# A change to a kernel

A Trainium2 kernel in Tile for eight cores. Each change is traced through the code before it is run; then its result is given, and at the end why.

## The inputs

From the reference program:

~~~python
kernel_name = 'mk_seq_postln_d1_jaxref_r8_88bb48'
~~~

The reference program's inputs, by name, type and shape, before any split over the cores:

~~~text
L0_attn_X: bfloat16 [8, 256, 256]
L0_attn_ln_g: bfloat16 [256]
L0_attn_ln_b: bfloat16 [256]
L0_attn_Wq: bfloat16 [256, 256]
L0_attn_bq: bfloat16 [256]
L0_attn_Wk: bfloat16 [256, 256]
L0_attn_bk: bfloat16 [256]
L0_attn_Wv: bfloat16 [256, 256]
L0_attn_bv: bfloat16 [256]
L0_attn_Wo: bfloat16 [256, 256]
L0_attn_bo: bfloat16 [256]
L0_ffn_gate_w: bfloat16 [64, 256]
L0_ffn_gate_up_proj: bfloat16 [64, 256, 192]
L0_ffn_down_proj: bfloat16 [64, 96, 256]
L0_ffn_shared_gate_w: bfloat16 [192, 256]
L0_ffn_shared_up_w: bfloat16 [192, 256]
L0_ffn_shared_down_w: bfloat16 [256, 192]
~~~

## The kernel

This version passes the check below. Parts that the changes do not touch are left out, as marked.

~~~python
import numpy as np
import ml_dtypes
import concourse.bass as bass
from concourse import mybir
BF = mybir.dt.bfloat16
F32 = mybir.dt.float32
F16 = mybir.dt.float16
F32R = mybir.dt.float32r
ALU = mybir.AluOpType
ACTF = mybir.ActivationFunctionType
AX = mybir.AxisListType
CORES = ("core_a", "core_b", "hbm")
EPS = 1e-5
E, CAP, I = 64, 64, 96
EG = 8
def input_shard_spec():
    return {"L0_attn_X": (CORES, None, None), "L0_ffn_gate_up_proj": (CORES, None, None), "L0_ffn_down_proj": (CORES, None, None)}
def _consts():
    a = np.zeros((128, 520), np.float32)
    p = np.arange(128)[:, None]
    f = np.arange(128)[None, :]
    a[:, 0:128] = p == f
    a[:, 128:256] = 1.0
    a[:, 256:384] = np.where(f > p, -1e30, 0.0)
    a[:, 384:512] = np.where(f < p, -1e30, 0.0)
    q = np.arange(128)
    a[:, 512] = (q // 16) % 2 == 0
    a[:, 513] = (q // 16) % 2 == 1
    a[:, 514:516] = 0.25 * a[:, 512:514]
    a[:, 516] = q % 32 == 16
    a[:, 517] = q % 32 == 0
    c = np.zeros((128, 800), np.float32)
    c[:, 0:512] = np.tile(np.repeat(np.arange(64) + 1, 2), 4)[None, :]
    c[:, 512:640] = p < f
    c[:, 640:768] = (p % 8 == f % 8) & (p // 8 < f // 8)
    c[:, 768] = np.arange(128) // 2 + 1
    c[:, 769] = np.arange(128) % 2 == 0
    c[:, 770] = np.arange(128) % 2 == 1
    c[:8, 776:784] = np.arange(8)[:, None] < np.arange(8)[None, :]
    s = np.zeros((128, 2, 4, 64, 2), np.float32)
    for row in range(128):
        kind, el = (row % 32) // 16, row % 16
        s[row, el // 8, el % 8 // 2, :, el % 2] = -1.0 if kind else 2.0 * (np.arange(64) - 31)
    return tuple(v.astype(ml_dtypes.bfloat16) for v in (a, c, s.reshape(128, 1024)))
def kernel(tc, ins, outs):
    nc = tc.nc
    out = outs[0]
    sp, act, dve, pool, pe = nc.sync, nc.scalar, nc.vector, nc.gpsimd, nc.tensor
    ca, cc_, cs_ = _consts()
    cadram = nc.inline_tensor(ca, name="kca")
    ccdram = nc.inline_tensor(cc_, name="kcc")
    csdram = nc.inline_tensor(cs_, name="kcs")
    from contextlib import ExitStack
    with ExitStack() as st:
        sb = st.enter_context(tc.sbuf_pool(name="sb", bufs=1))
        pst = ExitStack()
        ps = pst.enter_context(tc.psum_pool(name="ps", bufs=1))
        st.enter_context(tc.manual_schedule())
        def T(shape, dt, name, **kw):
            return sb.tile(shape, dt, name=name, **kw)
        def PA(k, name):
            return ps.tile([128, 1024], F32, name=name, tag=f"A{k}")
        def PB(k, name):
            return ps.tile([128, 2, 512], F32, name=name, tag=f"B{k}")
        x = T([128, 2, 256], BF, "x")
        sp.dma_start(out=x[:], in_=ins["L0_attn_X"][0].rearrange("(i p) d -> p i d", p=128))
        ca_ = T([128, 520], BF, "ca")
        act.dma_start(out=ca_[:], in_=cadram[:, :])
        ident, ones, maskneg, maskT = (ca_[:, i * 128:(i + 1) * 128] for i in range(4))
        rows = T([1, 6, 256], BF, "rows")
        W = {n: T([128, 2, 256], F32R, n) for n in ("Wq", "Wk", "Wv", "Wo")}
        def ldrow(q, i, n):
            q.dma_start(out=rows[:, i, :], in_=ins["L0_attn_" + n][:].unsqueeze(0))
        def ldw(n):
            pool.dma_start(out=W[n][:], in_=ins["L0_attn_" + n][:, :].rearrange("(k p) d -> p k d", p=128))
# ... lines 76 to 81 left out
        pid = dve.partition_id()
# ... lines 83 to 85 left out
        ldrow(sp, 2, "bv")
        ldrow(sp, 3, "bo")
        gw = T([64, 256], BF, "gw")
        sp.dma_start(out=gw[:], in_=ins["L0_ffn_gate_w"][:, :])
        cst = T([128, 800], BF, "cst")
        sp.dma_start(out=cst[:], in_=ccdram[:, :])
        iota, U, Lmat = cst[:, 0:512], cst[:, 512:640], cst[:, 640:768]
        sg = T([96, 2, 256], BF, "sg")
        sp.dma_start(out=sg[:], in_=ins["L0_ffn_shared_gate_w"][:, :].rearrange("(k p) d -> p k d", p=96))
        su = T([96, 2, 256], BF, "su")
        sp.dma_start(out=su[:], in_=ins["L0_ffn_shared_up_w"][:, :].rearrange("(k p) d -> p k d", p=96))
        sd = T([128, 2, 192], BF, "sd")
        sp.dma_start(out=sd[:], in_=ins["L0_ffn_shared_down_w"][:, :].rearrange("(k p) d -> p k d", p=128))
        bob = T([128, 256], BF, "bob")
        sp.dma_start(out=bob[:], in_=ins["L0_attn_bo"][:].unsqueeze(0).to_broadcast([128, 256]))
        xb = T([128, 2, 256], F32R, "xb")
        wgu = T([128, 2 * EG * 192 + 32], BF, "wgu")
        for k in range(2):
            sp.dma_start(out=wgu[:, k * EG * 192:(k + 1) * EG * 192].rearrange("p (e f) -> p e f", e=EG),
                         in_=ins["L0_ffn_gate_up_proj"][:, k * 128:(k + 1) * 128, :].rearrange("e p f -> p e f"))
        wdn = T([96, EG, 256], BF, "wdn")
        sp.dma_start(out=wdn[:], in_=ins["L0_ffn_down_proj"][:, :, :].rearrange("e p f -> p e f"))
        xall = [T([128, 8, 256], BF, f"xall{i}") for i in range(2)]
        call = T([8, 64], BF, "call")
        mwall = T([128, 8, 16], BF, "mwall")
        wwall = T([128, 8, 16], BF, "wwall")
        eall = [T([128, 8, 256], BF, f"eall{q}") for q in range(4)]
        fin = [T([128, 8, 256], BF, f"fin{i}") for i in range(2)]
        pw = T([1, 1], F32, "pw")
        pool.memset(pw[:], 1.0)
        mhalf = T([128, 2], F32, "mhalf")
        pool.memset(mhalf[:], -0.5)
        ldw("Wq")
        ldw("Wk")
        ldw("Wv")
        cc = st.enter_context(tc.collective(replica_groups=[list(range(8))], shared_outs=[xall[0][:], xall[1][:], call[:], mwall[:], wwall[:], *(t[:] for t in eall), fin[0][:], fin[1][:]], sems=11))
        sem_x0, sem_x1, sem_c, sem_m, sem_w, *sem_ef = cc.sems
        sem_e, sem_f = sem_ef[:4], sem_ef[4:]
        def warmup(tile, n):
            for _ in range(n):
                pe.matmul(tile, lhsT=warm[:, 0:128], rhs=warm[:], start=True, stop=True)
        def rstd(mv, rs):
            pool.tensor_scalar(out=mv[:, 1::2], in0=mv[:, 1::2], scalar1=EPS, scalar2=None, op0=ALU.add)
            pool.tensor_tensor(out=rs, in0=mv[:, 1::2], in1=mhalf[:, 0:rs.shape[-1]], op=ALU.pow)
        zt = []
        for k in range(2):
            zt.append(PA(k, f"zt{k}"))
        wu = PB(0, "wu")
        warmup(wu[:, 0, 0:256], 16)
        mv1 = T([128, 2, 2], F32, "mv1")
        rs1 = T([128, 2], F32, "rs1")
# ... lines 137 to 142 left out
        idf = T([128, 128], F32R, "idf")
        act.copy(out=idf[:], in_=ident)
# ... lines 145 to 149 left out
        def rowcols(c, i):
            for k in range(2):
                pe.matmul(pc[:, c + k:c + k + 1], lhsT=rows[:, i, k * 128:(k + 1) * 128], rhs=ones[0:1, 0:1], start=True, stop=True)
# ... lines 153 to 173 left out
        csel = T([128, 2, 4, 128], F32R, "csel")
# ... lines 175 to 177 left out
        QT = T([128, 2, 256], F32R, "QT")
        KT = [T([128, 256], F32R, f"KT{g}") for g in range(4)]
        P = [T([128, 4, 384], F16, f"P{g}") for g in range(4)]
# ... lines 181 to 184 left out
        def nxtA(name):
            return PA(next(nA) % 2, name)
        def proj(G):
            pq, pk = PB(0, "pq"), PB(1, "pk")
            for t, n_ in ((pq, "Wq"), (pk, "Wk")):
                for k in range(2):
                    pe.matmul(t[:, 0, 0:256], lhsT=W[n_][:, k, 128 * G:128 * G + 128], rhs=xT[:, k, :], start=(k == 0), stop=(k == 1))
            return pq.rearrange("p a b -> p (a b)"), pk.rearrange("p a b -> p (a b)")
        def evq(pq, G):
            act.activation(out=QT[:, G, :], in_=pq[:, 0:256], func=ACTF.Identity, scale=0.25, bias=biq[:, G:G + 1])
        def evk(pk, G):
            for r in range(2):
                if G == 0:
                    dve.tensor_scalar(out=KT[2 * G + r][:], in0=pk[:, 0:256], scalar1=kcol[:, r:r + 1], scalar2=bik[:, r, G:G + 1], op0=ALU.mult, op1=ALU.add)
                else:
                    act.activation(out=KT[2 * G + r][:], in_=pk[:, 0:256], func=ACTF.Identity, scale=kcol[:, r:r + 1], bias=bik[:, r, G:G + 1])
        def diag(s):
            return s.rearrange("p (a b) -> p a b", b=128)[:, 0::2, :]
        def masks(s, m, stop, fill=0):
            for n in range(fill or 2):
                jj = n % 2
                pe.matmul(diag(s[:, jj * 512:jj * 512 + 384]), lhsT=ident, rhs=m.unsqueeze(1).to_broadcast([128, 2, 128]), start=fill > 0, stop=stop)
        def rows_of(u, jj):
            return slice(64 * (u % 2) + 32 * jj, 64 * (u % 2) + 32 * jj + 32)
        def p1mm(s, u, c):
            g = u // 2
            for jj in range(2):
                r = rows_of(u, jj)
                cs = slice(jj * 512 + 128 * c, jj * 512 + 128 + 256 * c)
                pe.matmul(s[:, cs], lhsT=QT[r, g // 2, c * 128:(c + 1) * 128], rhs=KT[g][r, 0:128 + 128 * c], start=(c == 0), stop=False)
        def p2mm(s, u, c):
            g = u // 2
            for jj in range(2):
                r = rows_of(u, jj)
                cs = slice(jj * 512 + 256 * c, jj * 512 + 256 + 128 * c)
                pe.matmul(s[:, cs], lhsT=KT[g][r, c * 128:(c + 1) * 128], rhs=QT[r, g // 2, 128 * c:256], start=(c == 0), stop=False)
        def heads2(s, lo, hi_):
            return s[:, 0:768].rearrange("p (a b) -> p a b", b=128)[:, lo // 128::4, :] if hi_ - lo == 128 else s[:, 128:896].rearrange("p (a b) -> p a b", b=256)[:, 0::2, :]
        def rowmax(s, u):
            nv = nmp[u][:].rearrange("p i (j c) -> p i j c", j=4)
            j = 2 * (u % 2)
            for i, (lo, hi_) in enumerate(((0, 128), (128, 384))):
                dve.tensor_reduce(out=nv[:, i, j:j + 2, 0:1], in_=heads2(s, lo, hi_), axis=AX.X, op=ALU.max, negate=True)
# ... lines 228 to 230 left out
        sdT = T([96, 2, 256], BF, "sdT")
        WG = T([128, 2, 64], F32R, "WG")
        def spare(s):
            return s.rearrange("p (a b) -> p a b", b=512)[:, :, 384:512]
        def spare_b(s):
            return s.bitcast(BF).rearrange("p (a b) -> p a b", b=1024)[:, :, 768:1024]
        def side_in(h):
            for a in range(2):
                for k in range(2):
                    b = slice(k * 128, (k + 1) * 128)
                    if h == 3:
                        pe.transpose(spare_b(sa[h])[0:96, a, b], sd[:, k, a * 96:(a + 1) * 96], ident)
                    elif h == 4:
                        pe.transpose(spare_b(sa[h])[:, a, b], x[:, k, a * 128:(a + 1) * 128], ident)
                if h in (5, 6):
                    pe.transpose(spare(sa[h])[:, a].bitcast(F32R), W["Wo"][:, a, (h - 5) * 128:(h - 4) * 128], idf[:])
        def side_out(h):
            if h == 3:
                dve.tensor_copy(out=sdT[:], in_=spare_b(sa[h])[0:96])
            elif h == 4:
                for k in range(2):
                    dve.tensor_scalar(out=xbT[:, k, :], in0=spare_b(sa[h])[:, k], scalar1=bocol[:, k:k + 1], scalar2=None, op0=ALU.add)
            elif h in (5, 6):
                dve.tensor_copy(out=WoT[:, h - 5, :].rearrange("p (k d) -> p k d", k=2), in_=spare(sa[h]))
        def passes(first, second, fill=0):
            for u in second:
                sb_[u] = nxtA("s2") if u == 6 else PB(1 - u // 7 if u > 4 else u % 2, "s2").rearrange("p a b -> p (a b)")
# ... lines 258 to 276 left out
        def addmax(u, spare):
            nt = spare[:, 896:1024].bitcast(BF).rearrange("p (i q) -> p i q", i=2)
            for i in range(2):
                pe.transpose(nt[:, i, :], nmp[u][:, i, :], ident)
            r = slice(64 * (u % 2), 64 * (u % 2) + 64)
            act.copy(out=ntS[u][r], in_=nt[r])
        def submax(u):
            ss = sb_[u]
            for c in range(2):
                for jj in range(2):
                    r = rows_of(u, jj)
                    cs = slice(jj * 512 + 256 * c, jj * 512 + 256 + 128 * c)
                    pe.matmul(ss[:, cs], lhsT=ca_[r, 517:518].to_broadcast([32, 128]),
                              rhs=ntS[u][r].rearrange("p i q -> p (i q)")[:, 128 * c:256], start=False, stop=False)
        def expo(u):
            j = 2 * (u % 2)
            act.activation(out=P[u // 2][:, j:j + 2, :], in_=sb_[u].rearrange("p (a b) -> p a b", a=2)[:, :, 0:384], func=ACTF.Exp)
        def vproj():
            pv = PA(1, "pv")
            for i in range(2):
                pvi = pv[:, i * 512:i * 512 + 256]
                for k in range(2):
                    pe.matmul(pvi, lhsT=xT[:, k, i * 128:(i + 1) * 128], rhs=W["Wv"][:, k, :], start=(k == 0), stop=False)
                pe.matmul(pvi, lhsT=ones[0:1, :], rhs=rows[:, 2, :], start=False, stop=True)
            act.copy(out=va[:, :, :, 0:16], in_=pv.rearrange("p (i f) -> p i f", i=2)[:, :, 0:256].rearrange("p i (h d) -> p i h d", d=16))
        def attv(pa, g, i):
            for j in range(4):
                h = 8 * (g // 2) + 2 * j + g % 2
                src = ((0, 0),) if i == 0 else ((1, 0), (2, 1))
                o_ = pa[:, i * 512 + h * 17:i * 512 + h * 17 + 17]
                for n, (c, kt) in enumerate(src):
                    pe.matmul(o_, lhsT=P[g][:, j, c * 128:(c + 1) * 128], rhs=va[:, kt, h, :], start=(n == 0), stop=(n == len(src) - 1))
# ... lines 309 to 316 left out
        dve.bn_aggr(out=gmv[:], in_=gst[:])
        dve.tensor_scalar(out=gwc[:], in0=gw[:], scalar1=gmv[:, 0:1], scalar2=None, op0=ALU.subtract)
        vproj()
        passes([0], [], 2)
# ... lines 321 to 323 left out
        for k in range(2):
            pe.transpose(pk[:, 512 + k * 64:512 + (k + 1) * 64].bitcast(F32R), gwc[:, k * 128:(k + 1) * 128], idf[0:64, 0:64])
        bocol = T([128, 2], F32, "bocol")
        for k in range(2):
            pe.matmul(pk[:, 640 + k:641 + k], lhsT=rows[:, 3, k * 128:(k + 1) * 128], rhs=ones[0:1, 0:1], start=True, stop=True)
        evq(pq, 1)
        passes([2], [], 2)
        addmax(1, pk)
        dve.tensor_copy(out=gT[:].rearrange("p k e -> p (k e)"), in_=pk[:, 512:640])
        dve.tensor_copy(out=bocol[:], in_=pk[:, 640:642])
        evk(pk, 1)
        triB = T([8, 128], BF, "triB")
        dve.tensor_copy(out=triB[:], in_=cst[0:8, bass.ds(pid + 776, 1)].to_broadcast([8, 128]))
        parity = T([128, 2], F32, "parity")
        dve.tensor_copy(out=parity[:], in_=cst[:, 769:771])
        slotid = T([128, 1], F32, "slotid")
        dve.tensor_scalar(out=slotid[:], in0=cst[:, 768:769], scalar1=-32.0, scalar2=None, op0=ALU.add)
        sqb = T([128, 1], F32, "sqb")
        dve.tensor_scalar(out=sqb[:], in0=slotid[:], scalar1=slotid[:], scalar2=-1.0, op0=ALU.mult, op1=ALU.mult)
        dve.tensor_scalar(out=sqb[:], in0=sqb[:], scalar1=1.0, scalar2=None, op0=ALU.add)
        hz = T([96, 8, 64, 2], BF, "hz")
        pool.memset(hz[:], 0.0)
        pool.memset(wgu[:, 2 * EG * 192:], 0.0)
        for i in range(2):
            pool.tensor_tensor(out=xb[:, i, :], in0=x[:, i, :], in1=bob[:], op=ALU.add)
        pool.dma_start(out=csel[:].rearrange("p a b c -> p (a b c)"), in_=csdram[:, :])
        for h in range(3, 8):
            passes([h], [h - 3])
            addmax(h - 1, sb_[h - 3])
            expo(h - 3)
        def attn_v(g):
            for i in range(2):
                attv(pat, g, i)
# ... lines 357 to 371 left out
        wu = PB(1, "wu")
        warmup(wu[:, 0, 0:256], 6)
        attn_v(3)
        av = [T([128, 16, 16], F32R, f"av{i}") for i in range(2)]
        rc = T([128, 2, 16], F32, "rc")
        paa = pat.rearrange("p (i f) -> p i f", i=2)[:, :, 0:272].rearrange("p i (h c) -> p i h c", c=17)
        dve.reciprocal(out=rc[:].unsqueeze(3), in_=paa[:, :, :, 16:17])
        for i in range(2):
            dve.tensor_tensor(out=av[i][:], in0=paa[:, i, :, 0:16], in1=rc[:, i].unsqueeze(2).to_broadcast([128, 16, 16]), op=ALU.mult)
        pst.close()
        ps = st.enter_context(tc.psum_pool(name="ps2", bufs=1, reuse_waits="tile"))
        def P1(tag, name):
            return ps.tile([128, 512], F32, name=name, tag=f"t{tag}")
        tiles = [P1(k, f"first{k}") for k in range(8)]
        aT = [T([128, 2, 128], F32R, f"aT{i}") for i in range(2)]
        ys = [T([128, 256], F32, f"ys{i}") for i in range(2)]
        x1 = T([128, 2, 256], F32R, "x1")
        hi = [T([128, 256], BF, f"hi{i}") for i in range(2)]
        mv2 = [T([128, 2], F32, f"mv2{i}") for i in range(2)]
        rs2 = [T([128, 1], F32, f"rs2{i}") for i in range(2)]
        s62 = T([128, 2, 6], F32, "s62")
        sgT = T([128, 2, 192], BF, "sgT")
        suT = T([128, 2, 192], BF, "suT")
        mx = T([128, 2, 8], F32, "mx")
        nmx = T([128, 2], F32, "nmx")
        msk = T([128, 8, 2, 8], BF, "msk")
        ex = T([128, 2, 64], F32, "ex")
        sm = T([128, 2], F32, "sm")
        mwx = T([128, 8, 2, 8], BF, "mwx")
        po, at, lg = tiles[0:2], tiles[4:6], [t[:, 0:64] for t in tiles[6:8]]
        wtb = tiles[2][:].bitcast(BF)
        flat = "p k t -> p (k t)"
        for i in range(2):
            pe.matmul(po[i][:, 0:256], lhsT=idf[:], rhs=xb[:, i, :], start=True, stop=False)
        for i in range(2):
            for k in range(2):
                pe.matmul(lg[i], lhsT=xbT[:, k, i * 128:(i + 1) * 128], rhs=gT[:, k, :], start=(k == 0), stop=False)
        for i in range(2):
            for k in range(2):
                pe.transpose(at[i][:, k * 128:(k + 1) * 128].bitcast(F32R), av[i][:].rearrange("p h d -> p (h d)")[:, k * 128:(k + 1) * 128], idf[:])
        def fill(n):
            warmup(tiles[3][:, 256:512], n)
        fill(3)
        act.copy(out=aT[0][:].rearrange(flat), in_=at[0][:, 0:256])
# ... lines 416 to 427 left out
        def choose(i):
            dve.tensor_tensor(out=msk[:, :, i, :], in0=lg[i].rearrange(ce, e=8), in1=mx[:, i, 5:6].unsqueeze(2).to_broadcast([128, 8, 8]), op=ALU.is_ge)
        def stats(i):
            dve.bn_aggr(out=mv2[i][:], in_=s62[:, i])
            rstd(mv2[i], rs2[i][:])
        dve.bn_stats(out=s62[:, 0], in_=po[0][:, 0:256])
        dve.max(out=mx[:, 0, :], in_=lg[0])
# ... lines 435 to 440 left out
        for i in range(2):
            act.copy(out=ys[i][:], in_=po[i][:, 0:256])
        act.copy(out=sgT[:].rearrange("p k m -> p (k m)"), in_=wtb[:, 0:384])
        act.copy(out=suT[:].rearrange("p k m -> p (k m)"), in_=wtb[:, 384:768])
        inc_m = cc.remote_dma_broadcast_einops(mwall[:], msk[:].rearrange("p c i e -> p c (i e)"), remote_sem=sem_m, rearrange="R p S f -> S p R f")
        inc_x = [None, None]
        def normed(i):
            dve.tensor_scalar(out=hi[i][:], in0=ys[i][:], scalar1=mv2[i][:, 0:1], scalar2=rs2[i][:], op0=ALU.subtract, op1=ALU.mult)
            inc_x[i] = cc.remote_dma_broadcast_einops(xall[i][:], hi[i][:], remote_sem=(sem_x0, sem_x1)[i], repeat="R p f -> S p R f")
        normed(0)
        fill(1)
        cn = P1(5, "cn")
        for i in range(2):
            pe.matmul(cn[0:1, 0:64], lhsT=ones[:, 0:1], rhs=msk[:, :, i, :], start=(i == 0), stop=(i == 1))
            if i == 0:
                fill(4)
        ppt = P1(4, "pp")
        pp = ppt[:, 0:128].rearrange("p (i e) -> p i e", i=2)
        pe.matmul(pp[:, 0, :], lhsT=U, rhs=msk[:, :, 0, :], start=True, stop=True)
        pe.matmul(pp[:, 1, :], lhsT=U, rhs=msk[:, :, 1, :], start=True, stop=False)
        pe.matmul(pp[:, 1, :], lhsT=ones, rhs=msk[:, :, 0, :], start=False, stop=True)
        cnt = T([1, 64], BF, "cnt")
        dve.tensor_copy(out=cnt[:], in_=cn[0:1, 0:64])
        inc_c = cc.remote_dma_broadcast_einops(call[:], cnt[:], remote_sem=sem_c, repeat="R p c -> S (R p) c")
        normed(1)
        hT = T([128, 2, 256], BF, "hT")
        def turn(i):
            hTp = P1(i, f"hTp{i}")[:].bitcast(BF)
            for k in range(2):
                pe.transpose(hTp[:, k * 128:(k + 1) * 128], hi[i][:, k * 128:(k + 1) * 128], ident)
            act.copy(out=hT[:, :, i * 128:(i + 1) * 128], in_=hTp[:, 0:256].rearrange("p (k t) -> p k t", k=2))
        turn(0)
        fill(2)
        for i in range(2):
            dve.tensor_scalar(out=nmx[:, i:i + 1], in0=mx[:, i, 0:1], scalar1=rs2[i][:], scalar2=-1.0, op0=ALU.mult, op1=ALU.mult)
        posp = T([128, 2, 64], F32, "posp")
        far = T([128, 2, 64], F32, "far")
        def position():
            dve.tensor_scalar(out=far[:].rearrange("p i (c e) -> p i c e", e=8), in0=msk[:].rearrange("p c i e -> p i c e"),
                              scalar1=-99.0, scalar2=100.0, op0=ALU.mult, op1=ALU.add)
            dve.tensor_tensor(out=posp[:], in0=pp, in1=far[:], op=ALU.add)
        def weights():
            dve.reciprocal(out=sm[:], in_=sm[:])
            dve.tensor_tensor(out=mwx[:].rearrange("p c i e -> p i c e"), in0=ex[:].rearrange("p i (c e) -> p i c e", e=8),
                              in1=sm[:].unsqueeze(2).unsqueeze(3).to_broadcast([128, 2, 8, 8]), op=ALU.mult)
            return cc.remote_dma_broadcast_einops(wwall[:], mwx[:].rearrange("p c i e -> p c (i e)"), remote_sem=sem_w, rearrange="R p S f -> S p R f")
        shid = T([96, 512], BF, "shid")
        shg = T([96, 512], BF, "shg")
        cc.wait_inc(sem_m, inc_m, acquire=[mwall[:]])
        mf = wwall[:].rearrange("p r (i e) -> p (r i) e", e=8)
        ma = mwall[:].rearrange("p r f -> p (r f)")
        tct = P1(2, "tct")
        pe.matmul(tct[:, 0:1], lhsT=ma, rhs=ones[:, 0:1], start=True, stop=True)
        tcs = T([128, 1], BF, "tcs")
        dve.tensor_copy(out=tcs[:], in_=tct[:, 0:1])
        level = T([1, 1], mybir.dt.int32, "level")
        palt = P1(3, "palt")
        pal = palt[:, 0:128]
        pe.matmul(pal, lhsT=U, rhs=ma, start=True, stop=False)
        turn(1)
        for i in range(2):
            act.activation(out=ex[:, i, :], in_=lg[i], func=ACTF.Exp, bias=nmx[:, i:i + 1], scale=rs2[i][:], accum_out=sm[:, i:i + 1])
        slw = T([1, 1], F32, "slw")
        act.activation(out=slw[:], in_=pw[:], func=ACTF.Silu)
        position()
        pe.matmul(pal, lhsT=tcs[:].to_broadcast([128, 128]), rhs=Lmat, start=False, stop=True)
        before = tct[0:1, 8:16]
        pe.matmul(before, lhsT=tcs[:], rhs=Lmat[:, 64:72], start=True, stop=True)
        def shared(dst, wT):
            for m in range(2):
                for k in range(2):
                    pe.matmul(dst[:, m * 256:(m + 1) * 256], lhsT=wT[:, k, m * 96:(m + 1) * 96], rhs=hT[:, k, :], start=(k == 0), stop=(k == 1))
        gu0 = P1(0, "gu0")[0:96]
        shared(gu0, sgT)
        act.activation(out=shg[:], in_=gu0, func=ACTF.Silu)
        pall = T([128, 16, 8], BF, "pall")
        dve.scalar_tensor_tensor(out=pall[:].rearrange("p t e -> p (t e)"), in0=pal, scalar=1.0, in1=ma, op0=ALU.add, op1=ALU.mult)
        D = [None] * 16
        order = [2 * r + i for i in range(2) for r in range(4)]
        rest = list(range(8, 16))
        posk = T([128, 2, 4, 2, 16], F32R, "posk")
        gpos = T([128, 2, 64], F32, "gpos")
        bp = P1(2, "bpt")[:, 0:64]
        posT = T([128, 256], F32R, "posT")
        DT = [[T([128, 2, 256], BF, f"DT{b}_{c}") for c in range(8)] for b in range(2)]
        def spread(cp, b, banks, between=()):
            ts = [P1(t, f"dt{t}") for t in banks]
            for jj in range(2):
                for t in range(4):
                    r = slice(32 * t, 32 * t + 32)
                    pe.matmul(ts[t][:, jj * 256:(jj + 1) * 256], lhsT=csel[r, cp, 2 * b + jj, :], rhs=posT[r, :], start=True, stop=True)
            for t in range(4):
                if t == 2:
                    for q in between:
                        down(q)
                d = DT[b][2 * t + cp][:].rearrange("p j t -> p (j t)")
                if t % 2 == 0:
                    act.activation(out=d, in_=ts[t][:], func=ACTF.Relu, bias=sqb[:])
                else:
                    dve.tensor_scalar(out=d, in0=ts[t][:], scalar1=sqb[:], scalar2=0.0, op0=ALU.add, op1=ALU.max)
        def onehot(t):
            if D[t] is None:
                D[t] = T([128, 4, 64, 2], BF, f"D{t}")
            dve.tensor_tensor(out=D[t][:], in0=pall[:, t].rearrange("p (j h) -> p j h", h=2).unsqueeze(2).to_broadcast([128, 4, 64, 2]),
                              in1=iota.rearrange("p (j s h) -> p j s h", j=4, h=2), op=ALU.is_equal)
        gx = [P1(4 + k, f"gx{k}") for k in range(2)]
        def gather(t, first, last):
            for k in range(2):
                pe.matmul(gx[k][:], lhsT=xall[t % 2][:, t // 2, k * 128:(k + 1) * 128],
                          rhs=D[t][:].rearrange("p j s h -> p (j s h)"), start=first, stop=last)
        def slotw(t, b, first=False, last=False):
            for j in range(2):
                pe.matmul(bw[b][:, j, :], lhsT=D[t][:, 2 * b + j].rearrange("p s h -> p (s h)"), rhs=mf[:, t, 4 * b + 2 * j:4 * b + 2 * j + 2],
                          start=first and j == 0, stop=last and j == 1)
        onehot(order[0])
        onehot(order[1])
        with nc.allow_low_precision(reason="whole numbers"):
            dve.tensor_reduce(out=level[:], in_=before, axis=AX.X, op=ALU.min)
        for t in order[2:4]:
            onehot(t)
        inc_w = weights()
        for i in range(2):
            pool.tensor_scalar(out=x1[:, i, :], in0=ys[i][:], scalar1=mv2[i][:, 0:1], scalar2=rs2[i][:], op0=ALU.subtract, op1=ALU.mult)
        onehot(order[4])
        cc.wait_inc(sem_x0, inc_x[0], acquire=[xall[0][:]])
        for t in order[:3]:
            gather(t, t == order[0], False)
        cc.wait_inc(sem_c, inc_c, acquire=[call[:]])
        pe.matmul(bp, lhsT=triB[:], rhs=call[:], start=True, stop=True)
        dve.tensor_tensor(out=gpos[:], in0=bp.unsqueeze(1).to_broadcast([128, 2, 64]), in1=posp[:], op=ALU.add)
        pk_ = posk[:].rearrange("p i t k e -> p k i t e")
        g4 = "p i (t e) -> p i t e"
        dve.tensor_scalar(out=pk_[:, 0], in0=gpos[:].rearrange(g4, t=4), scalar1=-32.0, scalar2=34.0, op0=ALU.add, op1=ALU.min)
        dve.tensor_tensor(out=pk_[:, 1], in0=pk_[:, 0].bitcast(F32), in1=pk_[:, 0].bitcast(F32), op=ALU.mult)
        gather(order[3], False, False)
        for t in order[5:]:
            onehot(t)
        cc.wait_inc(sem_x1, inc_x[1], acquire=[xall[1][:]])
        gather(order[4], False, False)
        ptp = P1(3, "ptp")[:, 0:256]
        for i in range(2):
            pe.transpose(ptp[:, i * 128:(i + 1) * 128].bitcast(F32R), posk[:, i].rearrange("p t k e -> p (t k e)"), idf[:])
        act.copy(out=posT[:], in_=ptp)
        cc.wait_inc(sem_w, inc_w, acquire=[wwall[:]])
        bw = [P1(t, f"bwp{t}")[:, 0:4].rearrange("p (j h) -> p j h", h=2) for t in (2, 7)]
        for b in range(2):
            slotw(order[0], b, True)
        gather(order[5], False, False)
        spread(0, 0, (0, 1, 6, 3))
        gather(order[6], False, False)
        for t in rest:
            D[t] = T([128, 4, 64, 2], BF, f"D{t}")
        eng = (mybir.EngineType.PE, mybir.EngineType.DVE)
        fewest = nc.values_load(level[0:1, 0:1], engines=eng, min_val=0, max_val=1024,
                                skip_runtime_bounds_check_because="a count of tokens")
        with tc.If(fewest < 64, preferred_fallthrough_block=False) as cmp:
            for t in rest:
                onehot(t)
            for t in rest:
                gather(t, False, False)
            for t in rest:
                slotw(t, 0)
                slotw(t, 1)
        gather(order[7], False, True)
        for t in order[1:]:
            slotw(t, 0, last=t == order[7])
        gxs = [T([128, 2, 2, 2, 64], BF, f"gxs{b}") for b in range(2)]
        gxv = [gx[k][:].rearrange("p (j s h) -> p j h s", j=4, h=2) for k in range(2)]
        for b in range(2):
            act.copy(out=gxs[b][:, 0], in_=gxv[0][:, 2 * b:2 * b + 2])
            dve.tensor_copy(out=gxs[b][:, 1], in_=gxv[1][:, 2 * b:2 * b + 2])
        gps, ups = ([P1(((0, 1), (6, 3))[b][a], f"gu2{a}{b}")[0:128, 0:256].rearrange("p (e s) -> p e s", e=4) for b in range(2)] for a in range(2))
        def gateup(b):
            for off, dst in ((0, gps[b]), (96, ups[b])):
                for k in range(2):
                    for e in range(4):
                        c = (k * EG + 4 * b + e) * 192 + off
                        pe.matmul(dst[:, e, :], lhsT=wgu[:, c:c + 128], rhs=gxs[b][:, k, e // 2, e % 2, :], start=(k == e == 0), stop=(k == 1 and e == 3))
        sgm = T([96, 8, 64], BF, "sgm")
        eos = [T([128, 256], BF, f"eos{q}") for q in range(4)]
        inc_e = [None] * 4
        bws = [T([128, 2], F32, f"bws{b}") for b in range(2)]
        bwt = T([128, 4, 2], F32, "bwt")
        def hidden(b):
            act.activation(out=sgm[:, 4 * b:4 * b + 4, :], in_=gps[b][0:96], func=ACTF.Silu)
            for h in range(2):
                dve.tensor_tensor(out=hz[:, 4 * b + h:4 * b + 4:2, :, h], in0=sgm[:, 4 * b + h:4 * b + 4:2, :], in1=ups[b][0:96, h::2, :], op=ALU.mult)
        def slotw_sum(b):
            dve.tensor_tensor(out=bwt[:, 2 * b:2 * b + 2], in0=bw[b], in1=parity[:].unsqueeze(1).to_broadcast([128, 2, 2]), op=ALU.mult)
            dve.tensor_reduce(out=bws[b][:].unsqueeze(2), in_=bwt[:, 2 * b:2 * b + 2], axis=AX.X, op=ALU.add)
        def down(q):
            eo = P1(4 + q, "eo")
            for h in range(2):
                e = 2 * q + h
                pe.matmul(eo[:, 0:256], lhsT=hz[:, e].rearrange("p s h -> p (s h)"), rhs=wdn[:, e, :], start=(h == 0), stop=(h == 1))
            w = bws[q // 2][:, q % 2:q % 2 + 1]
            if q % 2 == 0:
                act.activation(out=eos[q][:], in_=eo[:, 0:256], func=ACTF.Copy, scale=w)
            else:
                dve.tensor_scalar(out=eos[q][:], in0=eo[:, 0:256], scalar1=w, scalar2=None, op0=ALU.mult)
            inc_e[q] = cc.remote_dma_broadcast_einops(eall[q][:], eos[q][:], remote_sem=sem_e[q], repeat="R p f -> S p R f")
        gateup(0)
        slotw_sum(0)
# ... lines 644 to 647 left out
        down(1)
        for t in order[1:]:
            slotw(t, 1, last=t == order[7])
        slotw_sum(1)
        spread(1, 0, (0, 1, 2, 3), (2, 3))
        acc = [P1(4 + i, f"acc{i}")[:, 0:256] for i in range(2)]
        for i in range(2):
            pe.matmul(acc[i], lhsT=idf[:], rhs=x1[:, i, :], start=True, stop=False)
        gu1 = P1(6, "gu1")[0:96]
        shared(gu1, suT)
        dve.tensor_tensor(out=shid[:], in0=shg[:], in1=gu1, op=ALU.mult)
        for n, (q, i) in enumerate(((0, 0), (0, 1), (1, 0), (1, 1), (2, 0), (3, 0), (2, 1), (3, 1))):
            if i == 0:
                cc.wait_inc(sem_e[q], inc_e[q], acquire=[eall[q][:]])
            for c in range(8):
                pe.matmul(acc[i], lhsT=DT[q // 2][c][:, q % 2, i * 128:(i + 1) * 128], rhs=eall[q][:, c, :], start=False, stop=(q == 3 and c == 7))
            if n == 0:
                spread(0, 1, (0, 1, 2, 3))
            if n == 1:
                for i_ in range(2):
                    for m in range(2):
                        pe.matmul(acc[i_], lhsT=shid[:, m * 256 + i_ * 128:m * 256 + (i_ + 1) * 128], rhs=sdT[:, m, :], start=False, stop=False)
                spread(1, 1, (0, 1, 2, 3))
        act.activation(out=slw[:], in_=pw[:], func=ACTF.Sqrt)
        epsb = T([128, 1], F32, "epsb")
        pool.memset(epsb[:], EPS)
        o = [T([128, 256], BF, f"o{i}") for i in range(2)]
        mv3 = T([128, 2, 2], F32, "mv3")
        rs3 = T([128, 2], F32, "rs3")
        s63 = T([128, 2, 6], F32, "s63")
        inc_f = [None, None]
        for i in range(2):
            dve.bn_stats(out=s63[:, i], in_=acc[i])
            dve.bn_aggr(out=mv3[:, i], in_=s63[:, i])
            act.activation(out=rs3[:, i:i + 1], in_=mv3[:, i, 1:2], func=ACTF.Sqrt, bias=epsb[:])
            dve.reciprocal(out=rs3[:, i:i + 1], in_=rs3[:, i:i + 1])
            dve.tensor_scalar(out=o[i][:], in0=acc[i], scalar1=mv3[:, i, 0:1], scalar2=rs3[:, i:i + 1], op0=ALU.subtract, op1=ALU.mult)
            inc_f[i] = cc.remote_dma_broadcast_einops(fin[i][:], o[i][:], remote_sem=sem_f[i], repeat="R p f -> S p R f")
        for i in range(2):
            cc.wait_inc(sem_f[i], inc_f[i], acquire=[fin[i][:]])
            (sp, act)[i].dma_start(out=out[:, i * 128:(i + 1) * 128, :].rearrange("r p d -> p r d"), in_=fin[i][:])
~~~

## The check

Each version is built for the chip and then run in the instruction-level simulator with its race detector on. The run must end, and the outputs must be finite and agree with the reference within bounds. A version can fail by a data race, a semaphore race, a deadlock, NaN or inf, wrong values, a read of memory that it has not written, or a refusal by the build. The simulator fills memory that was never written with NaN and refuses most reads of bytes that still belong to an earlier tile. Tile gives a tile its slot at its first write; tiles of one tag take their slots in the order in which the code first writes them, while other ready work may be reordered; a deadlock over slots is found when the kernel is built.

## Change 1, to the kernel above

~~~diff
--- before.py
+++ after.py
@@ -36,20 +36,23 @@
     c[:, 768] = np.arange(128) // 2 + 1
     c[:, 769] = np.arange(128) % 2 == 0
     c[:, 770] = np.arange(128) % 2 == 1
-    c[:8, 776:784] = np.arange(8)[:, None] < np.arange(8)[None, :]
     s = np.zeros((128, 2, 4, 64, 2), np.float32)
     for row in range(128):
         kind, el = (row % 32) // 16, row % 16
         s[row, el // 8, el % 8 // 2, :, el % 2] = -1.0 if kind else 2.0 * (np.arange(64) - 31)
-    return tuple(v.astype(ml_dtypes.bfloat16) for v in (a, c, s.reshape(128, 1024)))
+    w = np.zeros((128, 15, 128), np.float32)
+    w[:, 7] = p < f
+    w[:, 8:] = 1.0
+    return tuple(v.astype(ml_dtypes.bfloat16) for v in (a, c, s.reshape(128, 1024), w.reshape(128, 1920)))
 def kernel(tc, ins, outs):
     nc = tc.nc
     out = outs[0]
     sp, act, dve, pool, pe = nc.sync, nc.scalar, nc.vector, nc.gpsimd, nc.tensor
-    ca, cc_, cs_ = _consts()
+    ca, cc_, cs_, cw_ = _consts()
     cadram = nc.inline_tensor(ca, name="kca")
     ccdram = nc.inline_tensor(cc_, name="kcc")
     csdram = nc.inline_tensor(cs_, name="kcs")
+    cwdram = nc.inline_tensor(cw_, name="kcw")
     from contextlib import ExitStack
     with ExitStack() as st:
         sb = st.enter_context(tc.sbuf_pool(name="sb", bufs=1))
@@ -105,8 +108,11 @@
                          in_=ins["L0_ffn_gate_up_proj"][:, k * 128:(k + 1) * 128, :].rearrange("e p f -> p e f"))
         wdn = T([96, EG, 256], BF, "wdn")
         sp.dma_start(out=wdn[:], in_=ins["L0_ffn_down_proj"][:, :, :].rearrange("e p f -> p e f"))
-        xall = [T([128, 8, 256], BF, f"xall{i}") for i in range(2)]
-        call = T([8, 64], BF, "call")
+        ahead = T([128, 8, 128], BF, "ahead")
+        pid_sp = sp.partition_id()
+        sp.dma_start(out=ahead[:].rearrange("p t f -> p (t f)"), in_=cwdram[:, bass.ds(pid_sp * 128, 1024)])
+        xall = T([128, 8, 2, 256], BF, "xall")
+        mfull = T([128, 8, 128], BF, "mfull")
         mwall = T([128, 8, 16], BF, "mwall")
         wwall = T([128, 8, 16], BF, "wwall")
         eall = [T([128, 8, 256], BF, f"eall{q}") for q in range(4)]
@@ -118,7 +124,7 @@
         ldw("Wq")
         ldw("Wk")
         ldw("Wv")
-        cc = st.enter_context(tc.collective(replica_groups=[list(range(8))], shared_outs=[xall[0][:], xall[1][:], call[:], mwall[:], wwall[:], *(t[:] for t in eall), fin[0][:], fin[1][:]], sems=11))
+        cc = st.enter_context(tc.collective(replica_groups=[list(range(8))], shared_outs=[xall[:], mfull[:], mwall[:], wwall[:], *(t[:] for t in eall), fin[0][:], fin[1][:]], sems=11))
         sem_x0, sem_x1, sem_c, sem_m, sem_w, *sem_ef = cc.sems
         sem_e, sem_f = sem_ef[:4], sem_ef[4:]
         def warmup(tile, n):
@@ -332,8 +338,6 @@
         dve.tensor_copy(out=gT[:].rearrange("p k e -> p (k e)"), in_=pk[:, 512:640])
         dve.tensor_copy(out=bocol[:], in_=pk[:, 640:642])
         evk(pk, 1)
-        triB = T([8, 128], BF, "triB")
-        dve.tensor_copy(out=triB[:], in_=cst[0:8, bass.ds(pid + 776, 1)].to_broadcast([8, 128]))
         parity = T([128, 2], F32, "parity")
         dve.tensor_copy(out=parity[:], in_=cst[:, 769:771])
         slotid = T([128, 1], F32, "slotid")
@@ -385,7 +389,6 @@
         tiles = [P1(k, f"first{k}") for k in range(8)]
         aT = [T([128, 2, 128], F32R, f"aT{i}") for i in range(2)]
         ys = [T([128, 256], F32, f"ys{i}") for i in range(2)]
-        x1 = T([128, 2, 256], F32R, "x1")
         hi = [T([128, 256], BF, f"hi{i}") for i in range(2)]
         mv2 = [T([128, 2], F32, f"mv2{i}") for i in range(2)]
         rs2 = [T([128, 1], F32, f"rs2{i}") for i in range(2)]
@@ -446,39 +449,19 @@
         inc_x = [None, None]
         def normed(i):
             dve.tensor_scalar(out=hi[i][:], in0=ys[i][:], scalar1=mv2[i][:, 0:1], scalar2=rs2[i][:], op0=ALU.subtract, op1=ALU.mult)
-            inc_x[i] = cc.remote_dma_broadcast_einops(xall[i][:], hi[i][:], remote_sem=(sem_x0, sem_x1)[i], repeat="R p f -> S p R f")
+            inc_x[i] = cc.remote_dma_broadcast_einops(xall[:, :, i, :], hi[i][:], remote_sem=(sem_x0, sem_x1)[i], repeat="R p f -> S p R f")
         normed(0)
         fill(1)
-        cn = P1(5, "cn")
-        for i in range(2):
-            pe.matmul(cn[0:1, 0:64], lhsT=ones[:, 0:1], rhs=msk[:, :, i, :], start=(i == 0), stop=(i == 1))
-            if i == 0:
-                fill(4)
-        ppt = P1(4, "pp")
-        pp = ppt[:, 0:128].rearrange("p (i e) -> p i e", i=2)
-        pe.matmul(pp[:, 0, :], lhsT=U, rhs=msk[:, :, 0, :], start=True, stop=True)
-        pe.matmul(pp[:, 1, :], lhsT=U, rhs=msk[:, :, 1, :], start=True, stop=False)
-        pe.matmul(pp[:, 1, :], lhsT=ones, rhs=msk[:, :, 0, :], start=False, stop=True)
-        cnt = T([1, 64], BF, "cnt")
-        dve.tensor_copy(out=cnt[:], in_=cn[0:1, 0:64])
-        inc_c = cc.remote_dma_broadcast_einops(call[:], cnt[:], remote_sem=sem_c, repeat="R p c -> S (R p) c")
+        fill(4)
         normed(1)
+        mskm = T([128, 2, 64], BF, "mskm")
+        dve.tensor_copy(out=mskm[:].rearrange("p i (c e) -> p c i e", e=8), in_=msk[:])
+        inc_c = cc.remote_dma_broadcast_einops(mfull[:], mskm[:].rearrange("p i e -> p (i e)"), remote_sem=sem_c, repeat="R p f -> S p R f")
         hT = T([128, 2, 256], BF, "hT")
-        def turn(i):
-            hTp = P1(i, f"hTp{i}")[:].bitcast(BF)
-            for k in range(2):
-                pe.transpose(hTp[:, k * 128:(k + 1) * 128], hi[i][:, k * 128:(k + 1) * 128], ident)
-            act.copy(out=hT[:, :, i * 128:(i + 1) * 128], in_=hTp[:, 0:256].rearrange("p (k t) -> p k t", k=2))
-        turn(0)
+        hAB = T([128, 2, 256], BF, "hAB")
         fill(2)
         for i in range(2):
             dve.tensor_scalar(out=nmx[:, i:i + 1], in0=mx[:, i, 0:1], scalar1=rs2[i][:], scalar2=-1.0, op0=ALU.mult, op1=ALU.mult)
-        posp = T([128, 2, 64], F32, "posp")
-        far = T([128, 2, 64], F32, "far")
-        def position():
-            dve.tensor_scalar(out=far[:].rearrange("p i (c e) -> p i c e", e=8), in0=msk[:].rearrange("p c i e -> p i c e"),
-                              scalar1=-99.0, scalar2=100.0, op0=ALU.mult, op1=ALU.add)
-            dve.tensor_tensor(out=posp[:], in0=pp, in1=far[:], op=ALU.add)
         def weights():
             dve.reciprocal(out=sm[:], in_=sm[:])
             dve.tensor_tensor(out=mwx[:].rearrange("p c i e -> p i c e"), in0=ex[:].rearrange("p i (c e) -> p i c e", e=8),
@@ -497,12 +480,10 @@
         palt = P1(3, "palt")
         pal = palt[:, 0:128]
         pe.matmul(pal, lhsT=U, rhs=ma, start=True, stop=False)
-        turn(1)
         for i in range(2):
             act.activation(out=ex[:, i, :], in_=lg[i], func=ACTF.Exp, bias=nmx[:, i:i + 1], scale=rs2[i][:], accum_out=sm[:, i:i + 1])
         slw = T([1, 1], F32, "slw")
         act.activation(out=slw[:], in_=pw[:], func=ACTF.Silu)
-        position()
         pe.matmul(pal, lhsT=tcs[:].to_broadcast([128, 128]), rhs=Lmat, start=False, stop=True)
         before = tct[0:1, 8:16]
         pe.matmul(before, lhsT=tcs[:], rhs=Lmat[:, 64:72], start=True, stop=True)
@@ -510,31 +491,51 @@
             for m in range(2):
                 for k in range(2):
                     pe.matmul(dst[:, m * 256:(m + 1) * 256], lhsT=wT[:, k, m * 96:(m + 1) * 96], rhs=hT[:, k, :], start=(k == 0), stop=(k == 1))
-        gu0 = P1(0, "gu0")[0:96]
-        shared(gu0, sgT)
-        act.activation(out=shg[:], in_=gu0, func=ACTF.Silu)
+        warmup(P1(1, "idle")[:, 0:256], 6)
         pall = T([128, 16, 8], BF, "pall")
         dve.scalar_tensor_tensor(out=pall[:].rearrange("p t e -> p (t e)"), in0=pal, scalar=1.0, in1=ma, op0=ALU.add, op1=ALU.mult)
         D = [None] * 16
         order = [2 * r + i for i in range(2) for r in range(4)]
         rest = list(range(8, 16))
-        posk = T([128, 2, 4, 2, 16], F32R, "posk")
-        gpos = T([128, 2, 64], F32, "gpos")
-        bp = P1(2, "bpt")[:, 0:64]
-        posT = T([128, 256], F32R, "posT")
-        DT = [[T([128, 2, 256], BF, f"DT{b}_{c}") for c in range(8)] for b in range(2)]
-        def spread(cp, b, banks, between=()):
+        flat_m = mfull[:].rearrange("p r f -> p (r f)")
+        def tile_mask(t):
+            return mfull[:, t // 2, t % 2 * 64:t % 2 * 64 + 64]
+        def positions(s, bank):
+            bp = P1(bank, f"bp{s}")[:, 0:64]
+            n = 8 * s + 8
+            for t in range(n):
+                pe.matmul(bp, lhsT=ones if t < 8 * s else ahead[:, 15 * s + 7 - t - 7 * s, :], rhs=tile_mask(t), start=(t == 0), stop=(t == n - 1))
+            far = T([128, 64], F32, f"far{s}")
+            dve.tensor_scalar(out=far[:], in0=flat_m[:, bass.ds(pid * 64 + 512 * s, 64)], scalar1=-65.0, scalar2=34.0, op0=ALU.mult, op1=ALU.add)
+            posk = T([128, 4, 2, 16], F32R, f"posk{s}")
+            g4 = "p (t e) -> p t e"
+            dve.scalar_tensor_tensor(out=posk[:, :, 0], in0=bp.rearrange(g4, t=4), scalar=66.0, in1=far[:].rearrange(g4, t=4), op0=ALU.min, op1=ALU.add)
+            dve.tensor_tensor(out=posk[:, :, 1], in0=posk[:, :, 0].bitcast(F32), in1=posk[:, :, 0].bitcast(F32), op=ALU.mult)
+            return posk
+        def turned(s, posk, bank):
+            ptp = P1(bank, f"ptp{s}")[:, 0:128]
+            pe.transpose(ptp.bitcast(F32R), posk[:].rearrange("p t k e -> p (t k e)"), idf[:])
+            posT = T([128, 128], F32R, f"posT{s}")
+            if s:
+                dve.tensor_copy(out=posT[:], in_=ptp)
+            else:
+                act.copy(out=posT[:], in_=ptp)
+            return posT
+        DT = [[[T([128, 2, 2, 128], BF, f"DT{s}{b}_{t}") for t in range(4)] for b in range(2)] for s in range(2)]
+        def spread(s, b, posT, banks, between=()):
             ts = [P1(t, f"dt{t}") for t in banks]
-            for jj in range(2):
-                for t in range(4):
-                    r = slice(32 * t, 32 * t + 32)
-                    pe.matmul(ts[t][:, jj * 256:(jj + 1) * 256], lhsT=csel[r, cp, 2 * b + jj, :], rhs=posT[r, :], start=True, stop=True)
+            for cp in range(2):
+                for jj in range(2):
+                    for t in range(4):
+                        r = slice(32 * t, 32 * t + 32)
+                        c = (2 * cp + jj) * 128
+                        pe.matmul(ts[t][:, c:c + 128], lhsT=csel[r, cp, 2 * b + jj, :], rhs=posT[r, :], start=True, stop=True)
             for t in range(4):
                 if t == 2:
                     for q in between:
                         down(q)
-                d = DT[b][2 * t + cp][:].rearrange("p j t -> p (j t)")
-                if t % 2 == 0:
+                d = DT[s][b][t][:].rearrange("p c j t -> p (c j t)")
+                if t % 2 == 0 and s == 0:
                     act.activation(out=d, in_=ts[t][:], func=ACTF.Relu, bias=sqb[:])
                 else:
                     dve.tensor_scalar(out=d, in0=ts[t][:], scalar1=sqb[:], scalar2=0.0, op0=ALU.add, op1=ALU.max)
@@ -546,7 +547,7 @@
         gx = [P1(4 + k, f"gx{k}") for k in range(2)]
         def gather(t, first, last):
             for k in range(2):
-                pe.matmul(gx[k][:], lhsT=xall[t % 2][:, t // 2, k * 128:(k + 1) * 128],
+                pe.matmul(gx[k][:], lhsT=xall[:, t // 2, t % 2, k * 128:(k + 1) * 128],
                           rhs=D[t][:].rearrange("p j s h -> p (j s h)"), start=first, stop=last)
         def slotw(t, b, first=False, last=False):
             for j in range(2):
@@ -559,34 +560,36 @@
         for t in order[2:4]:
             onehot(t)
         inc_w = weights()
-        for i in range(2):
-            pool.tensor_scalar(out=x1[:, i, :], in0=ys[i][:], scalar1=mv2[i][:, 0:1], scalar2=rs2[i][:], op0=ALU.subtract, op1=ALU.mult)
         onehot(order[4])
-        cc.wait_inc(sem_x0, inc_x[0], acquire=[xall[0][:]])
-        for t in order[:3]:
+        cc.wait_inc(sem_x0, inc_x[0], acquire=[xall[:, :, 0, :]])
+        for t in order[:4]:
             gather(t, t == order[0], False)
-        cc.wait_inc(sem_c, inc_c, acquire=[call[:]])
-        pe.matmul(bp, lhsT=triB[:], rhs=call[:], start=True, stop=True)
-        dve.tensor_tensor(out=gpos[:], in0=bp.unsqueeze(1).to_broadcast([128, 2, 64]), in1=posp[:], op=ALU.add)
-        pk_ = posk[:].rearrange("p i t k e -> p k i t e")
-        g4 = "p i (t e) -> p i t e"
-        dve.tensor_scalar(out=pk_[:, 0], in0=gpos[:].rearrange(g4, t=4), scalar1=-32.0, scalar2=34.0, op0=ALU.add, op1=ALU.min)
-        dve.tensor_tensor(out=pk_[:, 1], in0=pk_[:, 0].bitcast(F32), in1=pk_[:, 0].bitcast(F32), op=ALU.mult)
-        gather(order[3], False, False)
-        for t in order[5:]:
+        for t in order[5:7]:
             onehot(t)
-        cc.wait_inc(sem_x1, inc_x[1], acquire=[xall[1][:]])
+        cc.wait_inc(sem_x1, inc_x[1], acquire=[xall[:, :, 1, :]])
+        dve.tensor_copy(out=hAB[:], in_=xall[:].rearrange("p (s r) i d -> p s (r i d)", s=2)[:, :, bass.ds(pid * 256, 256)])
+        cc.wait_inc(sem_c, inc_c, acquire=[mfull[:]])
+        posk = positions(0, 2)
+        room = P1(3, "room")[0:1, 0:64]
+        for t in range(8):
+            pe.matmul(room, lhsT=ones[:, 0:1], rhs=tile_mask(t), start=(t == 0), stop=(t == 7))
+        onehot(order[7])
+        room8 = T([1, 1], mybir.dt.int32, "room8")
+        with nc.allow_low_precision(reason="whole numbers"):
+            dve.tensor_reduce(out=room8[:], in_=room, axis=AX.X, op=ALU.min)
         gather(order[4], False, False)
-        ptp = P1(3, "ptp")[:, 0:256]
-        for i in range(2):
-            pe.transpose(ptp[:, i * 128:(i + 1) * 128].bitcast(F32R), posk[:, i].rearrange("p t k e -> p (t k e)"), idf[:])
-        act.copy(out=posT[:], in_=ptp)
+        posT = turned(0, posk, 3)
+        hTp = P1(0, "hTp")[:].bitcast(BF)
+        for s in range(2):
+            for k in range(2):
+                pe.transpose(hTp[:, k * 256 + s * 128:k * 256 + (s + 1) * 128], hAB[:, s, k * 128:(k + 1) * 128], ident)
+        act.copy(out=hT[:].rearrange("p k t -> p (k t)"), in_=hTp[:, 0:512])
         cc.wait_inc(sem_w, inc_w, acquire=[wwall[:]])
         bw = [P1(t, f"bwp{t}")[:, 0:4].rearrange("p (j h) -> p j h", h=2) for t in (2, 7)]
         for b in range(2):
             slotw(order[0], b, True)
         gather(order[5], False, False)
-        spread(0, 0, (0, 1, 6, 3))
+        spread(0, 0, posT, (1, 0, 6, 3))
         gather(order[6], False, False)
         for t in rest:
             D[t] = T([128, 4, 64, 2], BF, f"D{t}")
@@ -649,25 +652,42 @@
         for t in order[1:]:
             slotw(t, 1, last=t == order[7])
         slotw_sum(1)
-        spread(1, 0, (0, 1, 2, 3), (2, 3))
-        acc = [P1(4 + i, f"acc{i}")[:, 0:256] for i in range(2)]
-        for i in range(2):
-            pe.matmul(acc[i], lhsT=idf[:], rhs=x1[:, i, :], start=True, stop=False)
-        gu1 = P1(6, "gu1")[0:96]
+        spread(0, 1, posT, (0, 1, 2, 3), (2, 3))
+        def shared(dst, wT):
+            for m in range(2):
+                for k in range(2):
+                    pe.matmul(dst[:, m * 256:(m + 1) * 256], lhsT=wT[:, k, m * 96:(m + 1) * 96], rhs=hT[:, k, :], start=(k == 0), stop=(k == 1))
+        gu0 = P1(0, "gu0")[0:96]
+        shared(gu0, sgT)
+        act.activation(out=shg[:], in_=gu0, func=ACTF.Silu)
+        gu1 = P1(1, "gu1")[0:96]
         shared(gu1, suT)
         dve.tensor_tensor(out=shid[:], in0=shg[:], in1=gu1, op=ALU.mult)
-        for n, (q, i) in enumerate(((0, 0), (0, 1), (1, 0), (1, 1), (2, 0), (3, 0), (2, 1), (3, 1))):
-            if i == 0:
-                cc.wait_inc(sem_e[q], inc_e[q], acquire=[eall[q][:]])
+        acc = [P1(4 + s, f"acc{s}")[:, 0:256] for s in range(2)]
+        def residual(s, start, stop):
+            pe.matmul(acc[s], lhsT=ident, rhs=hAB[:, s, :], start=start, stop=stop)
+        def shared_down(s, start):
+            for m in range(2):
+                pe.matmul(acc[s], lhsT=shid[:, m * 256 + s * 128:m * 256 + (s + 1) * 128], rhs=sdT[:, m, :], start=start and m == 0, stop=False)
+        def combine(s, q, last=False):
             for c in range(8):
-                pe.matmul(acc[i], lhsT=DT[q // 2][c][:, q % 2, i * 128:(i + 1) * 128], rhs=eall[q][:, c, :], start=False, stop=(q == 3 and c == 7))
-            if n == 0:
-                spread(0, 1, (0, 1, 2, 3))
-            if n == 1:
-                for i_ in range(2):
-                    for m in range(2):
-                        pe.matmul(acc[i_], lhsT=shid[:, m * 256 + i_ * 128:m * 256 + (i_ + 1) * 128], rhs=sdT[:, m, :], start=False, stop=False)
-                spread(1, 1, (0, 1, 2, 3))
+                pe.matmul(acc[s], lhsT=DT[s][q // 2][c // 2][:, c % 2, q % 2, :], rhs=eall[q][:, c, :], start=False, stop=last and c == 7)
+        for q in range(4):
+            cc.wait_inc(sem_e[q], inc_e[q], acquire=[eall[q][:]])
+        residual(0, True, False)
+        shared_down(1, True)
+        more = nc.values_load(room8[0:1, 0:1], engines=eng, min_val=0, max_val=1024,
+                              skip_runtime_bounds_check_because="a count of tokens")
+        with tc.If(more < 64, preferred_fallthrough_block=False) as cmp:
+            posB = turned(1, positions(1, 2), 3)
+            for b in range(2):
+                spread(1, b, posB, (0, 1, 2, 3))
+            for q in range(4):
+                combine(1, q)
+        residual(1, False, True)
+        shared_down(0, False)
+        for q in range(4):
+            combine(0, q, q == 3)
         act.activation(out=slw[:], in_=pw[:], func=ACTF.Sqrt)
         epsb = T([128, 1], F32, "epsb")
         pool.memset(epsb[:], EPS)
@@ -676,13 +696,13 @@
         rs3 = T([128, 2], F32, "rs3")
         s63 = T([128, 2, 6], F32, "s63")
         inc_f = [None, None]
-        for i in range(2):
+        for i in (1, 0):
             dve.bn_stats(out=s63[:, i], in_=acc[i])
             dve.bn_aggr(out=mv3[:, i], in_=s63[:, i])
             act.activation(out=rs3[:, i:i + 1], in_=mv3[:, i, 1:2], func=ACTF.Sqrt, bias=epsb[:])
             dve.reciprocal(out=rs3[:, i:i + 1], in_=rs3[:, i:i + 1])
             dve.tensor_scalar(out=o[i][:], in0=acc[i], scalar1=mv3[:, i, 0:1], scalar2=rs3[:, i:i + 1], op0=ALU.subtract, op1=ALU.mult)
             inc_f[i] = cc.remote_dma_broadcast_einops(fin[i][:], o[i][:], remote_sem=sem_f[i], repeat="R p f -> S p R f")
-        for i in range(2):
+        for i in (1, 0):
             cc.wait_inc(sem_f[i], inc_f[i], acquire=[fin[i][:]])
-            (sp, act)[i].dma_start(out=out[:, i * 128:(i + 1) * 128, :].rearrange("r p d -> p r d"), in_=fin[i][:])
+            (sp, act)[i].dma_start(out=out[4 * i:4 * i + 4].rearrange("b (h p) d -> p (b h) d", p=128), in_=fin[i][:])
~~~

### Trace

1. Hunks in order.
- Constants: the block `c[:8, 776:784]` goes; `w` of 15 blocks of 128 columns arrives as `kcw`.
- Buffers: `ahead` [128,8,128] loaded by SP at `pid_sp * 128`; `xall` becomes one [128,8,2,256] tile; `mfull` [128,8,128] replaces `call`.
- `shared_outs` is renamed accordingly; `sems=11` stays.
- `triB`, `x1`, `cn`, `pp`, `cnt`, `turn`, `position` go. `mskm`, `hAB` arrive; `sem_c` now carries masks.
- An idle warmup on t1; `positions`, `turned`, and a new `spread` and `DT` indexed by half s.
- Wait order becomes x0, x1, c, w. `room` and `room8` are computed.
- Tail: `shared` on t0/t1, `acc` on t4/t5, a second `tc.If` holding all routed work for s=1.
- Output loops run 1, 0, with a new `out` pattern.

2. Does `ahead` stay in bounds and encode the prefix? Its block j is `w` block pid+j. For pid 7 the columns are 896 to 1919, and the width is 15*128 = 1920. The index `15 * s + 7 - t - 7 * s` is 8s+7-t, so with t = 8s+u the block is w[pid+7-u]. At u=pid this is block 7, `p < f`; at u<pid it is 8 or more, ones; at u>pid it is below 7, zeros. For s=1, t=8 gives index 7 and t=15 gives 0; t=0..7 use `ones`. The group starts at t=0 and stops at t=n-1. The sum is the exact count of earlier choices.

3. Do `hAB` and the masks name the same tile? `"p (s r) i d -> p s (r i d)"` gives 2048 columns per s; `pid * 256` selects r = 4s+pid//2, i = pid%2, which is tile 8s+pid. `far` reads column 64*pid+512*s of `flat_m`; a tile holds 64 columns, so that is tile 8s+pid too, the last end being 448+512+64 = 1024. `mskm` is filled through `"p i (c e) -> p c i e"`, so each rank's 128 columns are (i, expert), as `tile_mask` expects. All three agree.

4. Position values. Before: selected pos+1-32, clipped at 34. Now `-65*m+34` is -31 when selected and 34 when not, and `min(bp, 66)` is added. Selected pos 0 gives -31, 63 gives 32, and 66 or more gives 35. Unselected lies in 34..100. The slots span -31..32, and spread forms 1-(pos-slot)^2, so pos 33 gives at most 0 and Relu or max removes it. Does a square of 10000 in F32R harm? At 100 the nearest slot gives about -4623, so even coarse rounding stays negative; values near 34 have squares near 1156, the size already used. Closed.

5. Do DT indices match? `posk` rows are (t,k,e16). `csel` maps el to cp=el//8, pair (el%8)//2, parity el%2. Spread puts (cp,jj) at `(2 * cp + jj) * 128`, ending at column 512, one bank. `combine` reads `DT[s][q // 2][c // 2][:, c % 2, q % 2, :]`: for c=5, q=3 that is b=1, t=2, cp=1, jj=1. Consistent. The four row tiles write four distinct banks, so the PSUM page's warning about different row tiles in one bank is not met. Each 128-column write is a one-matmul group with its own start; the Trainium skill on PSUM says start clears bits, not data, so earlier blocks survive.

6. Tag order.
- t0: first0, `hTp`, dt, gps, dt, `gu0`, then dt inside the If.
- t1: first1, `idle`, dt, ups, dt, `gu1`.
- t2: first2, `tct`, `bp0`, bw, dt, `bp1`.
- t3: first3, `palt`, `room`, `ptp0`, dt, ups.

Is any tile needed after its successor is first written? `level` reads `before` ahead of `positions(0, 2)`; `pall` reads `pal` ahead of `room`; `room8` reads `room` ahead of `turned`. `fill` last touches first3 before `palt`. po[1] is consumed by `ys` before `idle`. t4 and t5 pass from at to gx to eo to `acc`, with no held reader. No cycle appears.

7. Do the cross-core waits hang? The printed sends m, x0, x1, c and w all precede the waits on x0, x1, c and w, and w is sent after the wait on m, whose send comes earlier still. The e sends all come from `down`, before the four e waits. The eleven semaphores keep one stream each. Acquires cover the `xall` half that each wait guards, `xall[:, :, 0, :]` and `xall[:, :, 1, :]`, disjoint 512-byte runs, and `hAB` is copied after both. The masks are read after `acquire=[mfull[:]]`. No race results.

8. New If. Its registers load on PE and DVE. Inside, s=1 makes `turned` use `dve.tensor_copy` and `t % 2 == 0 and s == 0` sends all four evacuations to DVE; the matmuls are PE. So no other engine appears. Nothing created inside is read outside except `acc[1]`, opened before it by `shared_down(1, True)` and closed after it by `residual(1, False, True)`. If skipped, every expert has at least 64 choices in tiles 0..7, so no token of tiles 8..15 gets a slot, and adding nothing is right. The earlier If makes its D tiles outside, while here `far1`, `posk1`, `posT1` and PSUM tiles are made inside; no printed line forbids that, so it stays an uncertainty.

9. acc groups: acc[0] starts with `residual(0, True, False)` and ends at q=3, c=7; acc[1] starts at m=0. They are separate banks. The residual is now bf16 `hAB` instead of F32R `x1`, a relative error near 2^-9 before a LayerNorm with bf16 output, and the shared path already used bf16. A small loss.

10. Operands. `scalar_tensor_tensor` has one PSUM input (`bp`) and one SBUF input, within the one-PSUM-input rule of the Trainium skill's PSUM page. The dynamic slices are on DVE with `pid` from DVE, and on SP with `pid_sp`. `room8` is int32 under `allow_low_precision`. `ahead` is written by its DMA before PE reads it. SBUF growth is a few KiB; DT stays 16 tiles of 1024 bytes.

11. Output. `fin[i]` slot R holds tile 8i+R; `out[4*i:4*i+4]` with `"b (h p) d -> p (b h) d"` has b = R//2, h = R%2, and the b stride is twice the h stride, so the merge holds. This matches tile 2r+i of the old layout.

12. No fault follows from the printed lines. The riskiest new access is the conditional s=1 accumulation into `acc[1]`, closed by its start before and its stop after the If, and by engines confined to PE and DVE. The remaining doubt is tile creation in the If and how the builder takes the strided shared destinations. The forecast is a pass.

Verdict before the run: it passes the check (chance of passing: 72 in 100).

### Result

The version passed the check.

## Why change 1 passed

A near version deadlocked:

~~~text
concourse.bass_interp.DeadlockException: Deadlock detected!
Tile palt_712 (needed by I-713, InstMatmult from kernel.py::482) is waiting for a slot of tag 't3' of pool 'ps2' (bufs=1); all of that tag's slots are held by first3_614.
If the tiles on a line above must be live at the same time, raise bufs= for their tag or give some of them another tag.
Core 0, ins I-718, InstMatmult from kernel.py::487 deadlocked waiting for instruction I-713, InstMatmult from kernel.py::482 to start in instruction I-718
Core 0, ins I-719, InstMatmult from kernel.py::489 deadlocked waiting for instruction I-718, InstMatmult from kernel.py::487 to start in instruction I-719
[cut]
~~~

From that version to this one:

~~~diff
--- before.py
+++ after.py
@@ -492,5 +492,5 @@
                 for k in range(2):
                     pe.matmul(dst[:, m * 256:(m + 1) * 256], lhsT=wT[:, k, m * 96:(m + 1) * 96], rhs=hT[:, k, :], start=(k == 0), stop=(k == 1))
-        fill(6)
+        warmup(P1(1, "idle")[:, 0:256], 6)
         pall = T([128, 16, 8], BF, "pall")
         dve.scalar_tensor_tensor(out=pall[:].rearrange("p t e -> p (t e)"), in0=pal, scalar=1.0, in1=ma, op0=ALU.add, op1=ALU.mult)
~~~

The place that could most easily have broken is tag `t3` of pool `ps2`, which has `bufs=1`. `fill` writes `tiles[3][:, 256:512]`, so each `fill` call keeps the tile `first3` in use. `palt = P1(3, "palt")` asks for the same slot and is first written by `pe.matmul(pal, lhsT=U, rhs=ma, start=True, stop=False)`.

The near version called `fill(6)` after that matmul. Then `first3` still had a later user, so its slot could not be released; `palt` waited for the release, and the later PE work stood behind `palt`. The message says just this: `palt_712` needs a slot of tag 't3' and "all of that tag's slots are held by first3_614".

The passing line, `warmup(P1(1, "idle")[:, 0:256], 6)`, gives the filler its own tile on `t1`. That slot's earlier tile, `first1`, is `po[1]`, last read by `bn_stats` (likely in the left-out lines) and by the `ys` copy, both before this point. The next `t1` tile comes later, in `spread(0, 0, posT, (1, 0, 6, 3))`. The last `fill` is now `fill(2)`, before `palt`.

The rule comes from the message, the stated slot rule and the order that `tc.manual_schedule()` fixes: with one slot and the engine's order fixed, no use of the old tile may follow the new tile's first write on the same engine.

The trace in hindsight. The forecast was right. Step 6 decided it: it asked whether a tile is needed after its successor's first write and closed t3 with "`fill` last touches first3 before `palt`", which is the point on which the two versions differ.

Step 10's "DT stays 16 tiles of 1024 bytes" is true: the old DT was 2 × 8 tiles of 2·256 bf16, 1024 bytes each, and the new one is 2·2·4 = 16 tiles of 2·2·128 bf16, also 1024 bytes. Step 6's tag lists are incomplete: t1 and t2 also get the `dt` tiles of the If, and t3 after `ups` gets the `dt` of `spread(0, 1, posT, (0, 1, 2, 3), (2, 3))`, then `ptp1` and the `dt` tiles of the If. `bp1` and `ptp1` are read before the `dt` tiles that follow them are written, so the step's conclusion stands.

The pass settles step 8's doubt over tiles made inside the If, and step 12's over strided shared destinations, for the checker; no run on a chip is shown. `bn_stats` of the second half rests on left-out lines.

To carry over. When a change moves or keeps warm-up matmuls in a kernel under `tc.manual_schedule()` whose PSUM tags have one slot, list every use of the old tile of that tag and check that none follows the first write of the next tile of the tag.
